# A change to a kernel

A Trainium2 kernel in raw Bass. Each change is traced through the code before it is run; then its result is given, and at the end why.

## The inputs

The reference program's inputs, by name, type and shape:

~~~text
L0_attn_x: float32 [4, 1024, 128]
L0_attn_Wq: float32 [128, 128]
L0_attn_Wk: float32 [128, 128]
L0_attn_Wv: float32 [128, 128]
L0_attn_Wo: float32 [128, 128]
L0_attn_W_down_kv: float32 [128, 32]
L0_attn_W_up_k: float32 [32, 128]
L0_attn_W_up_v: float32 [32, 128]
L0_ffn_w_router: float32 [128, 8]
L0_ffn_fc1_w: float32 [8, 128, 256]
L0_ffn_fc2_w: float32 [8, 128, 128]
L0_ffn_gate_w: float32 [128, 256]
L0_ffn_up_w: float32 [128, 256]
L0_ffn_down_w: float32 [256, 128]
~~~

## The kernel

This version passes the check below. Parts that the changes do not touch are left out, as marked.

~~~python
from contextlib import ExitStack
import numpy as np
import concourse.bass as bass
from concourse import mybir
F32 = mybir.dt.float32
F32R = mybir.dt.float32r
BF16 = mybir.dt.bfloat16
I32 = mybir.dt.int32
U32 = mybir.dt.uint32
ALU = mybir.AluOpType
ACT = mybir.ActivationFunctionType
AX_X = mybir.AxisListType.X
P = 128
HEADS = 16
HD = 8
CLAMP = 10000.0
DECAY_RATE = 0.01 * 0.01
EPS = 1e-5
SCORE_LIMIT = 40.0
SUM_LIMIT = 1e16
NPART = 2
GROUPS = [(0, 3, 0, 32), (3, 6, 32, 64), (6, 7, 64, 80)]
GROUP = GROUPS[-1][1]
BLOCKS = GROUPS[-1][3]
def shape_constants(S, D):
    pos = np.arange(S, dtype=np.float64) - S // 2
    rows = np.stack([np.exp(-DECAY_RATE * pos), np.exp(DECAY_RATE * pos)]).astype(np.float32)
    j, i = np.arange(P)[:, None].astype(np.float64), np.arange(P)[None, :].astype(np.float64)
    diag = np.exp(-2 * DECAY_RATE * np.maximum(j - i, 0.0))
    head_sum = np.zeros((P, 32))
    head_sum[np.arange(D), np.arange(D) // HD] = 1.0
    lane = np.tile(np.arange(8, dtype=np.float64), (P, 4))
    product = np.arange(P) // HD % (NPART * NPART)
    sign = -np.stack([product // NPART, product % NPART], axis=1)
    rows_of = [np.tril(np.ones((8, 8)), -1), np.tril(np.ones((GROUP, GROUP)), -1), P * np.arange(GROUP * 4), np.arange(BLOCKS)]
    pack = np.concatenate([np.eye(P), diag, head_sum, lane, np.triu(np.ones((P, P)), 1), np.ones((P, P))]
                          + [np.tile(r.reshape(1, -1), (P, 1)) for r in rows_of] + [sign], axis=1).astype(np.float32)
    c = np.arange(2 * S - P, dtype=np.float64)[None, :]
    band = np.exp(-DECAY_RATE * np.abs(c - j - (S - P))).astype(np.float32)
    return rows, pack, band
def block_kernel(nc, x, Wq, Wk, Wv, Wo, Wd, Wuk, Wuv, Wr, fc1, fc2, gate_w, up_w, down_w,
                 decay_rows, const_pack, decay_band, out):
    B, S, D = x.shape
    L = Wd.shape[1]
    E, _, F2 = fc1.shape
    F = F2 // 2
    NT = S // P
    HALF = S // 2
    CT = HALF // P
    NCH = B * 2
    QUADS = HEADS // 4
    NQ = NCH * QUADS
    TPC = QUADS * NT
    TILES = NCH * TPC
    NE = E + gate_w.shape[1] // F
    UB = 4
    UNITS = BLOCKS // UB
    HROWS = NPART * NPART * HD
    SCALE = float(np.float32(1.0) / (np.sqrt(np.float32(D)) + np.float32(1e-8)))
    NORM_LIMIT = (SCORE_LIMIT / SCALE) ** 2
    assert D == P and HEADS * HD == P and F == P and S == 1024 and NE == E + 2 and 4 * HROWS == P and E == 8
    for c0, c1, b0, b1 in GROUPS:
        assert (b1 - b0) * P >= 2 * HALF * (c1 - c0) + (E - 1) * (P - 1) and b0 % UB == b1 % UB == 0
    x_half = x.rearrange("b (h t p) d -> (b h) p t d", h=2, p=P)
    out_half = out.rearrange("b (h t p) d -> (b h) p t d", h=2, p=P)
    stack_dram = nc.dram_tensor("stack_dram", (2, NCH, HEADS * HROWS, 2 * HALF), F32, kind="Internal").ap()
    sorted_dram = nc.dram_tensor("sorted_dram", (BLOCKS * P, D), F32, kind="Internal").ap()
    result_dram = nc.dram_tensor("result_dram", (BLOCKS * P, D), F32, kind="Internal").ap()
    expert_dram = nc.dram_tensor("expert_dram", (E, P, 3 * F), F32, kind="Internal").ap()
    raw_dram = nc.dram_tensor("raw_dram", (2, P, S), F32, kind="Internal").ap()
    with ExitStack() as ctx:
        def sb(name, shape, dt=F32):
            return ctx.enter_context(nc.sbuf_tensor(name, shape, dt))
        def sem(name):
            return ctx.enter_context(nc.semaphore(name))
# ... lines 76 to 78 left out
        V = sb("V", [P, 2, NT, HEADS // 2, 3 * (HD + 1)])
# ... lines 80 to 120 left out
        before = cpk[:, 2 * P + 64:3 * P + 64]
# ... lines 122 to 124 left out
        def const_row(n):
            at[0] += n
            return cpk[:, at[0] - n:at[0]]
# ... lines 128 to 132 left out
        AHEAD = 4
# ... lines 134 to 145 left out
        YD, GD = len(y_blk), len(gathered)
# ... lines 147 to 158 left out
        ps = ctx.enter_context(nc.psum_tensor("ps", [P, 8, HALF], F32))
        bank = [ps[:, n, :] for n in range(8)]
        SLOTS, OUT_BANK, SIDE_BANK, BANKS = 3, 6, 7, 8
# ... lines 162 to 179 left out
        scores_ready, diag_done, exp_done, pv_done, o_evacuated = (sem(n) for n in (
            "scores_ready", "diag_done", "exp_done", "pv_done", "o_evacuated"))
        side_ready, side_kept = sem("side_ready"), sem("side_kept")
        chosen_ready, slots_ready = sem("chosen_ready"), sem("slots_ready")
        ring_ready, ring_by_dve, ring_by_act = sem("ring_ready"), sem("ring_by_dve"), sem("ring_by_act")
# ... lines 185 to 201 left out
        def crossing(c, kt):
            return kt // CT == c % 2
        crossings = [0]
        for n in range(2 * TILES):
            c, kt = n // 2 // TPC, n // 2 % NT
            crossings.append(crossings[-1] + crossing(c, kt))
        def side_places(c):
# ... lines 209 to 220 left out
            if c == 0:
                places.update({("v", 1): (1,), ("operand", 0): (2,), ("operand", 1): (3,), ("operand", 2): (4,), ("operand", 3): (5,),
                               ("operand", 4): (6,), ("k", 1): (7,), ("q", 1): (9,), ("xT", p): (11, 12), ("norm", 0): (13,), ("q", p): (14,),
                               ("k", p): (15, 16), ("v", p): (17, 18), ("norm", 1): (23,)})
            if c == NCH - 2:
                places["flag", 0] = (14,)
            gone = [n for n in places if n[0] in ("xT", "q", "k", "v", "norm") and p >= NCH and n[1] > 1
                    or n[0] in ("a", "wo", "x", "lg", "cnt") and d < 0 or n[0] == "cnt" and d >= GROUP or n[0] == "o" and n[1] < 0]
            for n in gone:
                del places[n]
            return dict(sorted(places.items(), key=lambda item: item[1]))
        def side_names(c):
            return list(side_places(c))
        numbers = {}
        for c in range(NCH):
            for name in side_names(c):
                numbers[name] = len(numbers) + 1
        SIDE_TOTAL = len(numbers)
        LAST = NCH - 1
        def piece(kind, *numbers):
            return [(kind,) + (n if isinstance(n, tuple) else (n,)) for n in numbers]
        work = piece("shared", 0) + piece("unit", *range(10)) + piece("shared", 1) + piece("unit", 10, 11) + piece("shared", 2)
        work += piece("unit", 12, 13) + piece("shared", 3) + piece("unit", 14, 15, 16) + piece("shared", 4) + piece("unit", 17, 18, 19)
        work += piece("shared", 5, 6) + piece("dense", *((LAST, e) for e in range(E))) + piece("shared", LAST)
        assert len(work) == UNITS + NCH + E * (NCH - GROUP) and [w[1] for w in work if w[0] == "unit"] == list(range(UNITS))
        FIRST_UNITS = GROUPS[0][3] // UB
        LAST_STEPS = {0: "o", 1: "a", 2: "wo", 6: "x", 8: "lg"}
        FINISH_AT = {0: (14, 15, 16), 1: (17, 18, 19), 2: (20, 21, 22), 3: (25, 26, 27), 4: (28, 29, 30), 5: (31, 32, 33), 6: (35, 36, 36), LAST: (36, 36, 36)}
        FINISH_ORDER = list(FINISH_AT)
        ROWS_AT = [22, 23, 31, 32, 35, 36, 36, 36]
        ring = {}
        def ring_names(k):
            names = []
            if k + 1 < len(work) and work[k + 1][0] == "unit":
                names += [("T",) + work[k + 1]]
            if k < len(work):
                w = work[k]
                for i in range(2 if w[0] == "shared" else 1):
                    names += [("p",) + w + (i,), ("g",) + w + (i,)]
            if k:
                names += [("dn",) + work[k - 1]]
            if k in LAST_STEPS:
                names += [("last", LAST_STEPS[k])]
            return names
        by_engine = {"dve": 0, "act": 0}
        for k in range(len(work) + 1):
            for name in ring_names(k):
                eng = "act" if name[0] in ("T", "p") or name[:2] == ("dn", "unit") else "dve"
                by_engine[eng] += 1
                ring[name] = (len(ring) + 1, eng, by_engine[eng])
        ring_order = list(ring)
        def fetch_after(c, i):
            n = [ring["dn", "unit", b1 // UB - 1][0] + (2 * CT * (c - c0) + i) * 3 // 2 for c0, c1, b0, b1 in GROUPS if c0 <= c < c1][0]
            k = FINISH_AT[c][0]
            return min(n, (ring[("g",) + work[k] + (0,)] if k < len(work) else ring[("dn",) + work[k - 1]])[0])
        def ring_bank(name):
            return bank[ring[name][0] % BANKS]
        pairs = [name[1:] for name in ring_order if name[0] == "p"]
        pair_no = {w: i for i, w in enumerate(pairs)}
        def pair_user(i):
            return ("dn",) + pairs[i][:-1]
        at = [0]
        def unit_weights(u):
            return w_first[u].rearrange("p (k n) -> p k n", k=UB) if u in w_first else wblk[u % AHEAD]
        def unit_rows(u):
            return x_first.get(u, x_blk[u % AHEAD])
        def small_tile(n, *dims):
            at[0] += n
            v = small[:, at[0] - n:at[0]]
            return v.rearrange("p (c k) -> p c k", c=CT) if dims else v
# ... lines 291 to 296 left out
        top_i = small_tile(CT * 8, 1).bitcast(U32)
        weights = [small_tile(CT * 8, 1) for _ in range(NCH - GROUP)]
        stats2 = [small_tile(CT * 6, 1) for _ in range(2)]
        w1, w2 = ([small_tile(CT) for _ in range(NCH)] for _ in range(2))
# ... lines 301 to 305 left out
        def quad(Q):
            return (0, 2, 1, 3)[Q % QUADS]
        OPERANDS = [(0, 0, 0), (1, 0, 0), (1, 0, 1), (0, 0, 1), (1, 1, 1)]
        OPERAND_BANKS = [7, 3, 2, 5, 4]
        def operand(Q, i):
            n, h, v = OPERANDS[i]
            return keys[:, Q, h, v, :] if n else queries[:, Q, v, :]
        def operand_weights(Q, i):
            return wide_w[:, Q, OPERANDS[i][0], :]
        def quad_columns(Q, w):
            return w[:, quad(Q) * 4 * HD:(quad(Q) + 1) * 4 * HD].rearrange("p (h d) -> p h d", h=4).unsqueeze(2).to_broadcast([P, 4, NPART * NPART, HD])
        def wide(Q, n):
            return wide_w[:, Q, n, :].rearrange("p (h i d) -> p h i d", h=4, i=NPART * NPART)
        def operand_x(i):
            n, h, v = OPERANDS[i]
            return x_scaled[2 * h + (v ^ n)]
        def stack_rows(n, p, i):
            return stack_dram[n, p].rearrange("(h i d) s -> i h d s", h=HEADS, i=NPART * NPART)[i]
        def stage_part(n, p, i):
            a = i // NPART if n == 0 else i % NPART
            return stage[:, p % 2, n, a, :, :].rearrange("r v s -> r (v s)").bitcast(F32)
        def tok(t):
            return slice(t * P, (t + 1) * P)
        def by_tile(v):
            return v.rearrange("p (t d) -> p t d", t=CT)
        PARTS = NPART * NPART * 16
        @block.sync
        def _(sp):
            def load_x(p):
                sp.dma_start(by_tile(x_tok[:, p % 2, :]), x_half[p]).then_inc(x_loaded[p % 2], 16)
            def load_res(d):
                if d >= 2:
                    sp.wait_ge(side_kept, numbers["wo", d - 2])
                sp.dma_start(by_tile(x_res[:, d % 2, :]), x_half[d]).then_inc(res_loaded[d % 2], 16)
            def load_quad(Q):
                c, g, u = Q // QUADS, quad(Q), Q % 2
                rows = slice(g * P, (g + 1) * P)
                near, far, v = c % 2, 1 - c % 2, 1 - c % 2
                sp.dma_start(keys[:, u, near, :, :].rearrange("r v s -> r (v s)").bitcast(F32),
                             stack_dram[1, c, rows, :]).then_inc(stack_loaded[u], 16)
                sp.dma_start(keys[:, u, far, v, :].bitcast(F32),
                             stack_dram[1, c // 2 * 2 + far, rows, v * HALF:(v + 1) * HALF]).then_inc(stack_loaded[u], 16)
                sp.dma_start(queries[:, u, :, :].rearrange("r v s -> r (v s)").bitcast(F32),
                             stack_dram[0, c, rows, :]).then_inc(stack_loaded[u], 16)
            def store_parts(n, p, s, cols=slice(0, 2 * HALF)):
                for i in range(NPART * NPART):
                    sp.dma_start(stack_rows(n, p, i)[:, :, cols], stage_part(n, p, i)[:, cols]).then_inc(s, 16)
# ... lines 353 to 368 left out
            def load_registers(n):
                for j in range(len(block_reg), min(len(block_reg) + n, BLOCKS)):
                    block_reg.append(sp.value_load(block_e[0:1, j:j + 1], min_val=0, max_val=E - 1))
            def load_rows(u):
                sp.dma_start(unit_rows(u).rearrange("p (k d) -> p k d", k=UB),
                             sorted_dram[u * HALF:(u + 1) * HALF, :].rearrange("(k p) d -> p k d", p=P)).then_inc(unit_rows_loaded[u % AHEAD], 16)
            def load_weights(u):
                if u >= AHEAD:
                    sp.wait_ge(ring_ready, ring["dn", "unit", u - AHEAD][0])
                for k in range(UB):
                    sp.dma_start(unit_weights(u)[:, k, :], expert_dram[bass.ds(block_reg[u * UB + k], 1), :, :].rearrange("o p n -> (o p) n")).then_inc(blocks_loaded[u % AHEAD], 16)
            block_reg = []
            for Q in range(NQ):
# ... lines 382 to 394 left out
                if Q == 1:
# ... lines 396 to 402 left out
                    sp.dma_start(sorted_dram.rearrange("(u p r) d -> p u (r d)", p=P, r=UB),
                                 y_pre[:, :].unsqueeze(1).to_broadcast([P, UNITS, HALF])).then_inc(rows_cleared, 16)
                if g == 0:
                    load_res(c)
# ... lines 407 to 412 left out
                if c == NCH - 1:
                    sp.wait_ge(slots_ready, 2)
                    load_registers(8)
                if g == 3 and c == NCH - 3:
# ... lines 417 to 422 left out
                    sp.dma_start(dn_sb[:, E:NE, :], down_w.rearrange("(j i) h -> i j h", j=2)).then_inc(s_experts, 16)
            sp.wait_ge(rows_sent[0], 2 * GROUPS[0][1] * CT * 16)
            sp.wait_ge(split_by_pool, 2 * NCH - 4)
            load_rows(0)
            load_rows(1)
            sp.wait_ge(experts_joined, 32)
            load_weights(0)
            sp.wait_ge(side_kept, numbers["v", LAST])
            load_rows(2)
            load_rows(3)
            load_weights(1)
            sp.wait_ge(scores_ready, 2 * TILES)
            load_weights(2)
            sp.wait_ge(pv_done, TILES)
            load_weights(3)
            sp.wait_ge(slots_ready, 2 * len(GROUPS))
            for u in range(UNITS):
                if u + AHEAD < UNITS:
# ... lines 441 to 474 left out
        def _(pool):
            links = [0]
            def link(ins):
                links[0] += 1
                ins.then_inc(pool_chain, 1)
                pool.wait_ge(pool_chain, links[0])
            def rest(ins):
                links[0] += 1
                ins.then_inc(pool_chain, 1)
            def split(n, p, v):
                h = p % 2
                src, tab = qk[:, h, n, :], rows_sb[:, v ^ n, h * HALF:(h + 1) * HALF]
                hi, lo = (stage[:, h, n, a, v, :] for a in range(NPART))
                rest(nc.gpsimd.tensor_tensor(hi, src, tab, ALU.mult))
                link(nc.gpsimd.tensor_tensor(pool_f[:, v, :], src, tab, ALU.mult))
                rest(nc.gpsimd.tensor_tensor(lo, pool_f[:, v, :], hi.bitcast(F32), ALU.subtract))
            def split_end():
                pool.wait_ge(pool_chain, links[0])
                pool.sem_inc(split_by_pool, 1)
            def square(n, p):
                src = qk[:, p % 2, n, :]
                return nc.gpsimd.tensor_tensor(squares[:, n, :], src, src, ALU.mult)
            def squares_of(p):
                if p:
                    pool.wait_ge(side_kept, numbers["norm", p - 1])
                rest(square(0, p))
                square(1, p).then_inc(squared, 1)
            def ln1_rows(d):
                pool.wait_ge(var_ready, d + 1)
                link(nc.gpsimd.tensor_tensor(rstd, var, mhalf, ALU.pow))
                rows = by_tile(xn[:, d, :])
                link(nc.gpsimd.tensor_tensor(rows, by_tile(y_pre[:, :]), mv[:, :, 0:1].to_broadcast([P, CT, P]), ALU.subtract))
                nc.gpsimd.tensor_tensor(rows, rows, rstd.unsqueeze(2).to_broadcast([P, CT, P]), ALU.mult).then_inc(xn_ready, 1)
            def ln2_powers(i, n):
                pool.wait_ge(var2_ready, i + n)
                cols = slice(CT * i, CT * (i + n))
                means = mv2_all.rearrange("p (c k) -> p c k", k=2)[:, cols, 0]
                link(nc.gpsimd.tensor_tensor(rstd2_all[:, cols], var2_all[:, cols], mhalf_wide[:, 0:CT * n], ALU.pow))
                nc.gpsimd.tensor_tensor(shift2_all[:, cols], means, rstd2_all[:, cols], ALU.mult).then_inc(rstd2_ready, n)
            def gap_power(d):
                pool.wait_ge(gap_ready, d + 1)
                nc.gpsimd.tensor_tensor(gexp, ebase, gap, ALU.pow).then_inc(gexp_ready, 1)
            def send(k, begun, n):
                for s in range(2):
                    if n > 0:
                        pool.wait_ge(begun, n + 2 * s)
                    pool.indirect_dma_start(out=sorted_dram, out_offset=bass.IndirectOffsetOnAxis(ap=slots[:, s, k:k + 1], axis=0),
                                            in_=xn[:, k // CT, tok(k % CT)], in_offset=None,
                                            bounds_check=BLOCKS * P - 1, oob_is_err=False).then_inc(rows_sent[[k < c1 * CT for c0, c1, b0, b1 in GROUPS].index(True)], 16)
            def fetch(c):
                rows = [b1 * P for c0, c1, b0, b1 in GROUPS if c0 <= c < c1][0]
                if c >= GD:
                    pool.wait_ge(combined, c - GD + 1)
                for t in range(CT):
                    for s in range(2):
                        pool.wait_ge(ring_ready, fetch_after(c, 2 * t + s))
                        pool.indirect_dma_start(out=gathered[c % GD][:, s, tok(t)], out_offset=None, in_=result_dram[0:rows, :],
                                                in_offset=bass.IndirectOffsetOnAxis(ap=slots[:, s, c * CT + t:c * CT + t + 1], axis=0),
                                                bounds_check=rows - 1, oob_is_err=False).then_inc(results_gathered[c % GD], 16)
            nc.gpsimd.memset(mhalf_wide, -0.5).then_inc(consts_done, 1)
            nc.gpsimd.memset(ebase, float(np.e)).then_inc(consts_done, 1)
            def first_parts(n, p, triangles):
                for v in triangles:
                    split(n, p, v)
                pool.wait_ge(pool_chain, links[0])
                pool.sem_inc(first_split, 1)
            pool.wait_ge(s_wq, 16)
            for Q in range(2):
                nc.gpsimd.tensor_copy(wide(Q, 0), quad_columns(Q, Wq_sb)).then_inc(weights_wide, 1)
            pool.wait_ge(fold_copied, 3)
            nc.gpsimd.tensor_copy(wide(1, 1), quad_columns(1, wfold[:, 2, :])).then_inc(weights_wide, 1)
            pool.wait_ge(s_rows, 32)
            pool.wait_ge(first_kept, 3)
            first_parts(1, 0, (0, 1))
            pool.wait_ge(first_kept, 4)
            first_parts(0, 0, (0, 1))
            pool.wait_ge(side_kept, numbers["k", 1])
            first_parts(1, 1, (1,))
            squares_of(0)
            first_parts(1, 1, (0,))
            pool.wait_ge(side_kept, numbers["q", 1])
            first_parts(0, 1, (0, 1))
            squares_of(1)
            pool.wait_ge(consts_done, 3)
            for c in range(NCH):
                d, p = c - 1, c + 2
                if c == NCH - 1:
                    pool.wait_ge(slots_ready, 3)
                    for k in range(12, 15):
                        send(k, exp_done, 2 * (TPC * c + 4 + 2 * (k - 12)))
                if c == NCH - 2:
                    for k in range(2, 10):
                        send(k, exp_done, 2 * (TPC * c + 2 * k - 3))
                if p < NCH:
                    pool.wait_ge(side_kept, numbers["q", p])
                    if p < 4:
                        pool.wait_ge(first_stored, 3 * PARTS)
                    if p == 3:
                        pool.wait_ge(second_stored, 2 * PARTS)
                    elif p >= 4:
                        pool.wait_ge(parts_stored[p % 2], (p // 2 - 1) * 2 * PARTS)
                    split(0, p, 0)
                    split(0, p, 1)
                    split_end()
                    pool.wait_ge(side_kept, numbers["k", p])
                    squares_of(p)
                if d >= 0:
                    ln1_rows(d)
                if c == NCH - 2:
                    for k in range(10, 12):
                        send(k, exp_done, 2 * (TPC * c + 2 * k - 1))
                if c == NCH - 1:
                    for k in range(15, 19):
                        send(k, exp_done, 2 * (TPC * c + 12 + 2 * (k - 15)))
                if p < NCH:
                    split(1, p, 0)
                    split(1, p, 1)
                    split_end()
                if d >= 0:
                    gap_power(d)
                if c == NCH - 1:
                    for k in range(19, 24):
                        send(k, exp_done, 2 * (TPC * c + 21 + 2 * (k - 19)))
                if c == NCH - 3:
                    pool.wait_ge(rows_cleared, 16)
                    pool.wait_ge(slots_ready, 1)
                    for k in range(2):
                        send(k, exp_done, 2 * (TPC * c + 28 + 2 * k))
            pool.wait_ge(slots_ready, 5)
            for k in range(24, 28):
                send(k, exp_done, 2 * (TILES - 1) if k == 24 else 0)
            ln1_rows(LAST)
            gap_power(LAST)
            def units_stored(n):
                for buf in range(YD):
                    pool.wait_ge(results_stored[buf], 16 * len(range(buf, n, YD)))
            for c in range(GROUP):
                for c0, c1, b0, b1 in GROUPS:
                    if c == c0:
                        units_stored(b1 // UB)
                fetch(c)
                if c in (2, 5, 6):
                    ln2_powers({2: 0, 5: 2, 6: 4}[c], 2)
            pool.wait_ge(side_kept, numbers["flag", 0])
            fits = pool.value_load(flag[0:1, 0:1], min_val=0, max_val=P)
            ln2_powers(NCH - 2, 2)
            with pool.If(fits < P):
                pool.wait_ge(fast_over, 1)
                for d in range(NCH):
                    pool.wait_ge(gf_dve, 28 * d + 2)
                    nc.gpsimd.tensor_tensor(rstd, var, mhalf, ALU.pow).then_inc(gf_pool, 1)
                    pool.wait_ge(gf_dve, 28 * d + 5)
                    nc.gpsimd.tensor_tensor(gexp, ebase, gap, ALU.pow).then_inc(gf_pool, 1)
                    pool.wait_ge(gf_dve, 28 * d + 27)
                    nc.gpsimd.tensor_tensor(rstd2[0], var2[0], mhalf, ALU.pow).then_inc(gf_pool, 1)
        @block.scalar
        def _(act):
            act.dma_start(Wkv_sb[:, 0, :], Wk).then_inc(s_wkv, 16)
            act.dma_start(Wkv_sb[:, 1, :], Wv).then_inc(s_wkv, 16)
            act.dma_start(Wd_sb[:, :], Wd).then_inc(s_wkv, 16)
            act.dma_start(Wu_sb[:, 0, :], Wuk).then_inc(s_wkv, 16)
            act.dma_start(Wu_sb[:, 1, :], Wuv).then_inc(s_wkv, 16)
            act.dma_start(Wq_sb[:, :], Wq).then_inc(s_wq, 16)
            def keep_fold(k, dst, src):
                act.wait_ge(fold_done, k)
                nc.scalar.activation(dst, src, ACT.Copy).then_inc(fold_copied, 1)
            def keep_xT(h):
                act.wait_ge(first_turned, h + 1)
                nc.scalar.activation(xT[:, h, :], bank[h], ACT.Copy).then_inc(first_kept, 1)
            def round_operand(i):
                act.wait_ge(first_made, i + 1)
                nc.scalar.activation(operand(0, i), bank[OPERAND_BANKS[i]], ACT.Copy).then_inc(first_rounded, 1)
            def keep_first(k, n):
                act.wait_ge(first_ready, k)
                nc.scalar.activation(qk[:, 0, n, :], bank[k - 1], ACT.Copy).then_inc(first_kept, 1)
# ... lines 650 to 663 left out
            def exponential(n):
                m, j, s = n // 2, n % 2, n % SLOTS
                if m >= 3 and j == 0:
                    act.wait_ge(pv_done, m - 2)
                if crossing(m // TPC, m % NT):
                    act.wait_ge(diag_done, crossings[n + 1])
                else:
                    act.wait_ge(scores_ready, n + 1)
                nc.scalar.activation(probs[:, m % 3, 2 * j:2 * j + 2, :], ps[:, 2 * s:2 * s + 2, :], ACT.Exp, scale=SCALE).then_inc(exp_done, 1)
            for n in range(2 * TILES):
                exponential(n)
            def rows_out(i):
                c = FINISH_ORDER[i]
                act.wait_ge(rstd2_ready, i + 1)
                for t in range(CT):
                    last = nc.scalar.activation(acc[c][:, tok(t)], acc[c][:, tok(t)], ACT.Identity, bias=shift2[c][:, t:t + 1], scale=rstd2[c][:, t:t + 1])
                last.then_inc(out_ready, 1)
            def load_rows(u):
                for n, (c0, c1, b0, b1) in enumerate(GROUPS):
                    if n and u * UB == b0:
                        act.wait_ge(rows_sent[n], 2 * (c1 - c0) * CT * 16)
                act.dma_start(unit_rows(u).rearrange("p (k d) -> p k d", k=UB),
                              sorted_dram[u * HALF:(u + 1) * HALF, :].rearrange("(k p) d -> p k d", p=P)).then_inc(unit_rows_loaded[u % AHEAD], 16)
            def store_results(u):
                act.wait_ge(ring_by_act, ring["dn", "unit", u][2])
                act.dma_start(result_dram[u * HALF:(u + 1) * HALF, :].rearrange("(k p) d -> p k d", p=P),
                              y_blk[u % YD].rearrange("p (k d) -> p k d", k=UB)).then_inc(results_stored[u % YD], 16)
            act.wait_ge(pv_done, TILES)
            rows_done, unstored = 0, None
            for name in ring_order:
                while ring[name][0] > ring[("dn",) + work[ROWS_AT[rows_done] - 1]][0]:
                    rows_out(rows_done)
                    rows_done += 1
                number, eng, count = ring[name]
                if eng != "act":
                    continue
                act.wait_ge(ring_ready, number)
                if name[0] == "T":
                    nc.scalar.activation(xT_blk[:, name[2] % 2, :], ring_bank(name), ACT.Copy).then_inc(ring_by_act, 1)
                    u = name[2] + AHEAD
                    if u < UNITS:
                        load_rows(u)
                elif name[0] == "p":
                    i = pair_no[name[1:]]
                    if i >= 3:
                        act.wait_ge(ring_by_dve, ring[("g",) + pairs[i - 3]][2])
                    nc.scalar.activation(silu[:, i % 3, :], ring_bank(name), ACT.Silu).then_inc(ring_by_act, 1)
                else:
                    u = name[2]
                    if u >= YD:
                        act.wait_ge(results_stored[u % YD], 16 * (u // YD))
                    nc.scalar.activation(y_blk[u % YD], ring_bank(name), ACT.Copy).then_inc(ring_by_act, 1)
                if unstored is not None:
                    store_results(unstored)
                unstored = name[2] if name[:2] == ("dn", "unit") else None
            for i in range(rows_done, NCH):
                rows_out(i)
            act.wait_ge(side_kept, numbers["flag", 0])
            fits = act.value_load(flag[0:1, 0:1], min_val=0, max_val=P)
            with act.If(fits < P):
                act.wait_ge(fast_over, 1)
                for b in range(B):
                    with act.Fori(0, HEADS * NT) as n:
                        act.wait_ge(g_chain, n * 9 + (b * HEADS * NT * 9 + 7))
                        nc.scalar.activation(g_probs, g_scores, ACT.Exp, bias=g_stat[:, 0:1],
                                             accum_out=g_stat[:, 1:2]).then_inc(g_act, 1)
                    for d in (2 * b, 2 * b + 1):
                        for e in range(NE):
                            act.wait_ge(gf_pe, 24 * d + 5 + 2 * e)
                            nc.scalar.activation(silu[:, 0, :], bank[0], ACT.Silu).then_inc(gf_act, 1)
        @block.tensor
        def _(pe):
            mm = nc.tensor.matmul
            def turn(dst, src, tiles=range(CT)):
                for t in tiles:
                    last = nc.tensor.transpose(dst[:, tok(t)], src[:, tok(t)], ident)
                return last
            def first_operand(i):
                mm(bank[OPERAND_BANKS[i]], operand_weights(0, i), operand_x(i), start=True, stop=True).then_inc(first_made, 1)
# ... lines 743 to 773 left out
            def scores(n):
# ... lines 775 to 783 left out
                if n >= SLOTS:
                    pe.wait_ge(exp_done, n - SLOTS + 1)
                cut = min(max(kt * P - c % 2 * HALF, 0), HALF)
                for v, lo, hi in ((1, 0, cut), (0, cut, HALF)):
# ... lines 788 to 794 left out
            def outputs(m):
# ... lines 796 to 801 left out
                if kt == 0 and half == 0 and Q:
                    pe.wait_ge(o_evacuated, Q // 2)
                pe.wait_ge(exp_done, 2 * m + 2)
                for i in range(4):
                    last = mm(bank[OUT_BANK][32 * i:32 * i + 2 * (HD + 1), :],
# ... lines 807 to 810 left out
            def side(name):
                count[0] += 1
                assert numbers[name] == count[0], name
                if count[0] > 1:
                    pe.wait_ge(side_kept, count[0] - 1)
                return bank[SIDE_BANK]
            def out_project(dst, tiles=range(CT)):
                for t in tiles:
                    last = mm(dst[:, tok(t)], aT[:, tok(t)], Wo_sb[:, :], start=True, stop=True)
                return last
            def route(dst, d, tiles=range(CT)):
                for t in tiles:
                    last = mm(dst[:, t * E:(t + 1) * E], xnT[:, d, tok(t)], Wr_sb[:, :], start=True, stop=True)
                return last
# ... lines 825 to 884 left out
            def place(name):
# ... lines 886 to 888 left out
                if ring_count[0] <= BANKS:
# ... lines 890 to 893 left out
                    else:
                        pe.wait_ge(exp_done, 2 * TILES)
                else:
                    number, eng, k = ring[ring_order[ring_count[0] - 1 - BANKS]]
                    pe.wait_ge(ring_by_act if eng == "act" else ring_by_dve, k)
                return bank[n]
            def turn_block(u):
                dst = place(("T", "unit", u))
                pe.wait_ge(unit_rows_loaded[u % AHEAD], 16 * (u // AHEAD + 1))
                turn(dst, unit_rows(u)).then_inc(ring_ready, 1)
            def up(w, i, k):
                dst = place(("pg"[k],) + w + (i,))
                if w[0] == "unit":
                    u = w[1]
                    pe.wait_ge(ring_by_act, ring["T", "unit", u][2])
                    pe.wait_ge(blocks_loaded[u % AHEAD], UB * 16 * (u // AHEAD + 1))
                    for b in range(UB):
                        last = mm(dst[:, tok(b)], unit_weights(u)[:, b, k * F:(k + 1) * F], xT_blk[:, u % 2, tok(b)], start=True, stop=True)
                else:
# ... lines 913 to 915 left out
                    last = mm(dst, up_sb[:, e, k * F:(k + 1) * F], xnT[:, c, :], start=True, stop=True)
                last.then_inc(ring_ready, 1)
            def down(w):
                dst = place(("dn",) + w)
                hids = [hid[:, i % 4, :] for i, pair in enumerate(pairs) if pair[:-1] == w]
                pe.wait_ge(ring_by_dve, ring[("g",) + w + (len(hids) - 1,)][2])
                for t in range(CT):
# ... lines 923 to 926 left out
                    else:
                        mm(dst[:, tok(t)], hids[0][:, tok(t)], dn_sb[:, E, :], start=True, stop=False)
                        last = mm(dst[:, tok(t)], hids[1][:, tok(t)], dn_sb[:, E + 1, :], start=False, stop=True)
                last.then_inc(ring_ready, 1)
            def last_step(k):
                what = LAST_STEPS[k]
# ... lines 933 to 945 left out
                else:
                    pe.wait_ge(ring_by_dve, ring["last", "x"][2])
                    last = route(dst, LAST)
                last.then_inc(ring_ready, 1)
            pe.wait_ge(s_experts, 5 * 16)
            for k in range(len(work) + 1):
# ... lines 952 to 1021 left out
        def _(dve):
# ... lines 1023 to 1025 left out
            def rest(ins):
                links[0] += 1
                ins.then_inc(dve_chain, 1)
            def link(ins):
                rest(ins)
                dve.wait_ge(dve_chain, links[0])
            def keep_values(p, src):
                for half in range(2):
                    rest(copy(V[:, p // 2 % 2, CT * (p % 2):CT * (p % 2 + 1), :, 2 * half * (HD + 1):2 * half * (HD + 1) + HD],
                              src.rearrange("r (t w k d) -> r w t k d", t=CT, w=2, k=HEADS // 2)[:, half]))
                return nc.vector.bn_stats(vstat[:, p, :], src)
# ... lines 1037 to 1048 left out
            def scale_x(h, k):
                dve.wait_ge(first_kept, h + 1)
                tt(x_scaled[2 * h + k], xT[:, h, :], rows_sb[:, k, h * HALF:(h + 1) * HALF], ALU.mult).then_inc(scaled, 1)
            def second_parts(dst, src, i):
                return stt(dst, dst.bitcast(F32), sign[:, OPERANDS[i][0]:OPERANDS[i][0] + 1], src, ALU.mult, ALU.add)
            def first_operand(i):
                dve.wait_ge(first_rounded, i + 1)
                second_parts(operand(0, i), bank[OPERAND_BANKS[i]], i).then_inc(first_operands, 1)
# ... lines 1057 to 1062 left out
            def taken(name):
                count[0] += 1
                assert numbers[name] == count[0], name
                dve.wait_ge(side_ready, count[0])
                return bank[SIDE_BANK]
            def keep(name, dst):
                copy(dst, taken(name)).then_inc(side_kept, 1)
# ... lines 1070 to 1082 left out
            def aggregate(st, m, v, s, negated=None):
                for t in range(CT):
                    last = nc.vector.bn_aggr(m[:, t, :], st[:, t, :])
                link(last)
                if negated is not None:
                    link(ts(negated, negated, -1.0, None, ALU.mult))
                ts(v, m[:, :, 1], EPS, None, ALU.add).then_inc(s, 1)
            def statistics(src, st, m, v, s, negated=None):
                for t in range(CT):
                    last = nc.vector.bn_stats(st[:, t, :], src[:, tok(t)])
                link(last)
                aggregate(st, m, v, s, negated)
            def normal_rows(dst, src, m, r):
                for t in range(CT):
                    last = ts(dst[:, tok(t)], src[:, tok(t)], m[:, t, 0:1], r[:, t:t + 1], ALU.subtract, ALU.mult)
                return last
            def add_residual(src, d):
                dve.wait_ge(res_loaded[d % 2], 16 * (d // 2 + 1))
                if d:
                    dve.wait_ge(xn_ready, d)
                return tt(y_pre[:, :], src, x_res[:, d % 2, :], ALU.add)
            def keep_logits(b):
                return copy(logits, b[:, 0:CT * E].rearrange("t (c e) -> t c e", c=CT))
            def route_first():
                for t in range(CT):
                    last = nc.vector.max(top8[:, t, :], logits[:, t, :])
                link(last)
                return tt(gap, top8[:, :, 1], top8[:, :, 0], ALU.subtract)
            def route_lanes(d):
                for t in range(CT):
                    last = nc.vector.max_index(top_i[:, t, :], top8[:, t, :], logits[:, t, :])
                link(last)
                link(copy(idx_f, top_i))
                lanes = lane8.rearrange("t (c e) -> t c e", c=CT)
                for s in range(2):
                    rest(tt(onehot[:, s, d, :, :], lanes, idx_f[:, :, s:s + 1].to_broadcast([P, CT, E]), ALU.is_equal))
                dve.wait_ge(dve_chain, links[0])
            def route_weights(d):
                link(ts(w2[d], gexp, 1.0, None, ALU.add))
                link(nc.vector.reciprocal(w1[d], w2[d]))
                link(tt(w2[d], gexp, w1[d], ALU.mult))
            def route_dense(d, wts):
                rest(tt(eq1, onehot[:, 0, d, :, :], w1[d].unsqueeze(2).to_broadcast([P, CT, E]), ALU.mult))
                link(tt(eq2, onehot[:, 1, d, :, :], w2[d].unsqueeze(2).to_broadcast([P, CT, E]), ALU.mult))
                return tt(wts, eq1, eq2, ALU.add)
            def choose(d):
                link(tt(running[:, 1:CT + 1, :], onehot[:, 0, d, :, :], onehot[:, 1, d, :, :], ALU.add))
                for t in range(2, CT):
                    link(tt(running[:, t, :], running[:, t, :], running[:, t - 1, :], ALU.add))
                tt(running[:, CT, :], running[:, CT, :], running[:, CT - 1, :], ALU.add).then_inc(chosen_ready, 1)
# ... lines 1133 to 1135 left out
            def order_counts(c0, c1):
                n = c1 - c0
                totals, off = counts[:, c0:c1, CT, :], chunk_off_all[:, c0:c1, :]
                r = room[:, 0:n * E * n].rearrange("p (c e k) -> p c e k", c=n, e=E)
                earlier = before_c.rearrange("p (c k) -> p c k", c=GROUP)[:, c0:c1, c0:c1]
                link(tt(r, totals.rearrange("p k e -> p e k").unsqueeze(1).to_broadcast([P, n, E, n]),
                        earlier.unsqueeze(2).to_broadcast([P, n, E, n]), ALU.mult))
                link(reduce(off, r, AX_X, ALU.add))
                link(tt(total, off[:, n - 1, :], totals[:, n - 1, :], ALU.add))
            def order_blocks(c0, c1):
                n, off = c1 - c0, chunk_off_all[:, c0:c1, :]
                r = room[:, 0:E * n * 4].rearrange("p (e k) -> p e k", e=E)
                link(tt(r, total.unsqueeze(2).to_broadcast([P, E, n * 4]), steps[:, 0:n * 4].unsqueeze(1).to_broadcast([P, E, n * 4]), ALU.is_gt))
                link(reduce(blocks, r, AX_X, ALU.add))
                r = room[:, 0:E * E].rearrange("p (e k) -> p e k", e=E)
                link(tt(r, blocks.unsqueeze(1).to_broadcast([P, E, E]), before_e.rearrange("p (e k) -> p e k", e=E), ALU.mult))
                link(reduce(first_block, r, AX_X, ALU.add))
                rest(tt(past, first_block, blocks, ALU.add))
                link(stt(off, first_block.unsqueeze(1).to_broadcast([P, n, E]), float(P), off, ALU.mult, ALU.add))
            def order_rows(c0, c1, b0):
                n, off = c1 - c0, chunk_off_all[:, c0:c1, :]
                places = counts[:, c0:c1, 0:CT, :]
                link(tt(places, places, off.unsqueeze(2).to_broadcast([P, n, CT, E]), ALU.add))
                r = room[:, 0:2 * n * CT * E].rearrange("p (s c t e) -> p s c t e", s=2, c=n, t=CT)
                for s in range(2):
                    rest(tt(r[:, s], places, onehot[:, s, c0:c1, :, :], ALU.mult))
                dve.wait_ge(dve_chain, links[0])
                f = f_blocks[:, 0:2 * n * CT]
                link(reduce(f, room[:, 0:2 * n * CT * E].rearrange("p (k e) -> p k e", e=E), AX_X, ALU.add))
                ts(slots[:, :, c0 * CT:c1 * CT], f.rearrange("p (s k) -> p s k", s=2), float(b0 * P), None, ALU.add).then_inc(slots_ready, 1)
            def order_experts(b0, b1):
                n = b1 - b0
                r = room[:, 0:n * E].rearrange("p (k e) -> p k e", e=E)
                link(tt(r, past.unsqueeze(1).to_broadcast([P, n, E]), block_no[:, 0:n].unsqueeze(2).to_broadcast([P, n, E]), ALU.is_le))
                link(reduce(f_blocks[:, 0:n], r, AX_X, ALU.add))
                ts(block_e[:, b0:b1], f_blocks[:, 0:n], float(E - 1), None, ALU.min).then_inc(slots_ready, 1)
            def keep_norms(p):
                b = taken(("norm", p))
                rest(nc.vector.reduce_max(nmax[:, 0, p:p + 1], b[0:64, :], AX_X))
                nc.vector.reduce_sum(nmax[:, 1, p:p + 1], b[0:64, :], AX_X).then_inc(side_kept, 1)
# ... lines 1176 to 1188 left out
            def fix_diagonal(n):
                m, s = n // 2, n % SLOTS
                c, kt = m // TPC, m % NT
                if not crossing(c, kt):
                    return
                dve.wait_ge(scores_ready, n + 1)
                d = ps[:, 2 * s:2 * s + 2, tok(kt % CT)]
                tt(d, d, diag_fix.unsqueeze(1).to_broadcast([P, 2, P]), ALU.mult).then_inc(diag_done, 1)
            def evacuate(R):
                dve.wait_ge(pv_done, 2 * NT * (R + 1))
                copy(osb[:, R % 2, :], bank[OUT_BANK]).then_inc(o_evacuated, 1)
# ... lines 1200 to 1293 left out
            def from_ring(name):
                number, eng, k = ring[name]
                dve_count[0] += 1
                assert (eng, k) == ("dve", dve_count[0]), name
                dve.wait_ge(ring_ready, number)
                return ring_bank(name)
            def hidden(w):
                i = pair_no[w]
                b = from_ring(("g",) + w)
                dve.wait_ge(ring_by_act, ring[("p",) + w][2])
                if i >= 4:
                    dve.wait_ge(ring_ready, ring[pair_user(i - 4)][0])
                tt(hid[:, i % 4, :], silu[:, i % 3, :], b, ALU.mult).then_inc(ring_by_dve, 1)
            def add_down(w):
                b = from_ring(("dn",) + w)
                c = w[1]
                if w[0] == "shared":
                    if c >= GROUP:
                        dve.wait_ge(ring_by_dve, ring["dn", "dense", c, E - 1][2])
                    tt(acc[c], b, xn[:, c, :] if c < GROUP else acc[c], ALU.add).then_inc(ring_by_dve, 1)
                    return
                e = w[2]
# ... lines 1316 to 1321 left out
            def last_step(k):
# ... lines 1323 to 1328 left out
                elif what == "wo":
                    add_residual(b, LAST).then_inc(ring_by_dve, 1)
                    dve.wait_ge(ring_by_dve, ring["last", "wo"][2])
                    statistics(y_pre[:, :], stats, mv, var, var_ready)
                elif what == "x":
                    copy(xnT[:, LAST, :], b).then_inc(ring_by_dve, 1)
                else:
                    keep_logits(b).then_inc(ring_by_dve, 1)
# ... lines 1337 to 1343 left out
            def combine(c, s):
                if s == 0:
                    dve.wait_ge(results_gathered[c % GD], 2 * CT * 16 * (c // GD + 1))
                    dve.wait_ge(ring_by_dve, ring["dn", "shared", c][2])
                for t in range(CT):
                    last = stt(acc[c][:, tok(t)], gathered[c % GD][:, s, tok(t)], (w1, w2)[s][c][:, t:t + 1], acc[c][:, tok(t)], ALU.mult, ALU.add)
                if s == 0:
                    rest(last)
                    half_summed[c] = links[0]
                else:
                    last.then_inc(combined, 1)
            half_summed = {}
            def ln2_statistics(c):
                assert FINISH_ORDER[finished[0]] == c
                finished[0] += 1
                statistics(acc[c], stats2[finished[0] % 2], mv2[c], var2[c], var2_ready, mv2[c][:, :, 0])
            for k in range(len(work) + 1):
# ... lines 1361 to 1367 left out
                for c, steps_at in FINISH_AT.items():
# ... lines 1369 to 1373 left out
                    if steps_at[2] == k:
                        if c < GROUP:
                            dve.wait_ge(combined, c + 1)
                        else:
                            dve.wait_ge(ring_by_dve, ring["dn", "shared", c][2])
                        ln2_statistics(c)
            dve.wait_ge(side_kept, numbers["flag", 0])
# ... lines 1381 to 1403 left out
                                def g_link(ins):
                                    k[0] += 1
                                    ins.then_inc(g_chain, 1)
                                    dve.wait_ge(g_chain, n * 9 + (base * 9 + 1 + k[0]))
# ... lines 1408 to 1456 left out
_INS = ["L0_attn_x", "L0_attn_Wq", "L0_attn_Wk", "L0_attn_Wv", "L0_attn_Wo", "L0_attn_W_down_kv", "L0_attn_W_up_k",
        "L0_attn_W_up_v", "L0_ffn_w_router", "L0_ffn_fc1_w", "L0_ffn_fc2_w", "L0_ffn_gate_w", "L0_ffn_up_w", "L0_ffn_down_w"]
def kernel(**inputs):
# ... lines 1460 to 1465 left out
    for name, a in [(n, inputs[n]) for n in _INS] + list(consts.items()):
        a = np.ascontiguousarray(a)
        arrays[f"in_{name}"] = a
        args.append(nc.dram_tensor(f"in_{name}", a.shape, mybir.dt.from_np(a.dtype), kind="ExternalInput").ap())
    out = nc.dram_tensor("out_0", shape, F32, kind="ExternalOutput").ap()
# ... lines 1471 to 1474 left out
~~~

## The check

Each version is built for the chip and then run in the instruction-level simulator with its race detector on. The run must end, and the outputs must be finite and agree with the reference within bounds. A version can fail by a data race, a semaphore race, a deadlock, NaN or inf, wrong values, a read of memory that it has not written, or a refusal by the build. The simulator fills memory that was never written with NaN and refuses most reads of bytes that still belong to an earlier tile.

## Change 1, to the kernel above

~~~diff
--- before.py
+++ after.py
@@ -19,7 +19,7 @@
 SCORE_LIMIT = 40.0
 SUM_LIMIT = 1e16
 NPART = 2
-GROUPS = [(0, 3, 0, 32), (3, 6, 32, 64), (6, 7, 64, 80)]
+GROUPS = [(0, 3, 0, 32), (3, 7, 32, 72)]
 GROUP = GROUPS[-1][1]
 BLOCKS = GROUPS[-1][3]
 def shape_constants(S, D):
@@ -239,15 +239,15 @@
         LAST = NCH - 1
         def piece(kind, *numbers):
             return [(kind,) + (n if isinstance(n, tuple) else (n,)) for n in numbers]
-        work = piece("shared", 0) + piece("unit", *range(10)) + piece("shared", 1) + piece("unit", 10, 11) + piece("shared", 2)
-        work += piece("unit", 12, 13) + piece("shared", 3) + piece("unit", 14, 15, 16) + piece("shared", 4) + piece("unit", 17, 18, 19)
+        work = piece("shared", 0) + piece("unit", *range(8)) + piece("shared", 1, 2) + piece("unit", 8, 9) + piece("shared", 3)
+        work += piece("unit", 10, 11, 12) + piece("shared", 4) + piece("unit", *range(13, UNITS))
         work += piece("shared", 5, 6) + piece("dense", *((LAST, e) for e in range(E))) + piece("shared", LAST)
         assert len(work) == UNITS + NCH + E * (NCH - GROUP) and [w[1] for w in work if w[0] == "unit"] == list(range(UNITS))
         FIRST_UNITS = GROUPS[0][3] // UB
         LAST_STEPS = {0: "o", 1: "a", 2: "wo", 6: "x", 8: "lg"}
-        FINISH_AT = {0: (14, 15, 16), 1: (17, 18, 19), 2: (20, 21, 22), 3: (25, 26, 27), 4: (28, 29, 30), 5: (31, 32, 33), 6: (35, 36, 36), LAST: (36, 36, 36)}
+        FINISH_AT = {0: (14, 15, 16), 1: (17, 18, 19), 2: (20, 21, 22), 3: (28, 29, 30), 4: (33, 33, 33), LAST: (34, 34, 34), 5: (34, 34, 34), 6: (34, 34, 34)}
         FINISH_ORDER = list(FINISH_AT)
-        ROWS_AT = [22, 23, 31, 32, 35, 36, 36, 36]
+        ROWS_AT = [22, 23, 31, 32, 34, 34, 34, 34]
         ring = {}
         def ring_names(k):
             names = []
@@ -558,10 +558,6 @@
             pool.wait_ge(consts_done, 3)
             for c in range(NCH):
                 d, p = c - 1, c + 2
-                if c == NCH - 1:
-                    pool.wait_ge(slots_ready, 3)
-                    for k in range(12, 15):
-                        send(k, exp_done, 2 * (TPC * c + 4 + 2 * (k - 12)))
                 if c == NCH - 2:
                     for k in range(2, 10):
                         send(k, exp_done, 2 * (TPC * c + 2 * k - 3))
@@ -583,27 +579,27 @@
                 if c == NCH - 2:
                     for k in range(10, 12):
                         send(k, exp_done, 2 * (TPC * c + 2 * k - 1))
-                if c == NCH - 1:
-                    for k in range(15, 19):
-                        send(k, exp_done, 2 * (TPC * c + 12 + 2 * (k - 15)))
                 if p < NCH:
                     split(1, p, 0)
                     split(1, p, 1)
                     split_end()
                 if d >= 0:
                     gap_power(d)
-                if c == NCH - 1:
-                    for k in range(19, 24):
-                        send(k, exp_done, 2 * (TPC * c + 21 + 2 * (k - 19)))
                 if c == NCH - 3:
                     pool.wait_ge(rows_cleared, 16)
                     pool.wait_ge(slots_ready, 1)
                     for k in range(2):
                         send(k, exp_done, 2 * (TPC * c + 28 + 2 * k))
-            pool.wait_ge(slots_ready, 5)
-            for k in range(24, 28):
-                send(k, exp_done, 2 * (TILES - 1) if k == 24 else 0)
-            ln1_rows(LAST)
+            pool.wait_ge(slots_ready, 3)
+            first = GROUPS[0][1] * CT
+            for k in range(first, GROUP * CT):
+                i = 2 * (k - first)
+                if i < 8:
+                    send(k, exp_done, 2 * (TPC * LAST + 24 + i) if i >= 4 else 0)
+                else:
+                    send(k, ring_ready, (i - 8) // 2)
+                if k == first + 9:
+                    ln1_rows(LAST)
             gap_power(LAST)
             def units_stored(n):
                 for buf in range(YD):
@@ -613,11 +609,11 @@
                     if c == c0:
                         units_stored(b1 // UB)
                 fetch(c)
-                if c in (2, 5, 6):
-                    ln2_powers({2: 0, 5: 2, 6: 4}[c], 2)
+                if c in (2, 4, 6):
+                    ln2_powers(c - 2, 3 if c == 6 else 2)
             pool.wait_ge(side_kept, numbers["flag", 0])
             fits = pool.value_load(flag[0:1, 0:1], min_val=0, max_val=P)
-            ln2_powers(NCH - 2, 2)
+            ln2_powers(NCH - 1, 1)
             with pool.If(fits < P):
                 pool.wait_ge(fast_over, 1)
                 for d in range(NCH):
@@ -701,7 +697,7 @@
                 if name[0] == "T":
                     nc.scalar.activation(xT_blk[:, name[2] % 2, :], ring_bank(name), ACT.Copy).then_inc(ring_by_act, 1)
                     u = name[2] + AHEAD
-                    if u < UNITS:
+                    if u < UNITS and not FIRST_UNITS <= u < FIRST_UNITS + AHEAD:
                         load_rows(u)
                 elif name[0] == "p":
                     i = pair_no[name[1:]]
@@ -713,6 +709,9 @@
                     if u >= YD:
                         act.wait_ge(results_stored[u % YD], 16 * (u // YD))
                     nc.scalar.activation(y_blk[u % YD], ring_bank(name), ACT.Copy).then_inc(ring_by_act, 1)
+                if name == ("p", "shared", 1, 1):
+                    for u in range(FIRST_UNITS, FIRST_UNITS + AHEAD):
+                        load_rows(u)
                 if unstored is not None:
                     store_results(unstored)
                 unstored = name[2] if name[:2] == ("dn", "unit") else None
~~~

### Trace

1. Hunks in order.
- `GROUPS` goes from three groups to two, (0,3,0,32) and (3,7,32,72). BLOCKS drops from 80 to 72 and UNITS from 20 to 18. `sorted_dram`, `result_dram`, `room`, `f_blocks`, `block_e`, `rows_sent` and `slots_ready` counts follow.
- `work`, `FINISH_AT` and `ROWS_AT` are reordered. This renumbers the ring, and LAST now finishes before 5 and 6.
- Pool's sends for k = 12..27 move into one loop, paced by `exp_done` then `ring_ready`, with `ln1_rows(LAST)` inside it.
- `ln2_powers` batches become (0,2), (2,2), (4,3), (7,1).
- ACT's `load_rows` for units 8..11 moves from T of units 4..7 to after `("p","shared",1,1)`.

2. Capacity. Group 0: 32*128 = 4096 against 2*512*3 + 7*127 = 3961. Group 1: 40*128 = 5120 against 4096 + 889 = 4985. Both hold, and 32 and 72 divide by 4. One expert gets at most 4*512 = 2048 rows, or 16 blocks, and `steps[:, 0:n * 4]` has 16 entries. The assert passes.

3. Work list. shared0 is 0; units 0..7 are 1..8; shared 1,2 are 9,10; units 8,9 are 11,12; shared3 is 13; units 10..12 are 14..16; shared4 is 17; units 13..17 are 18..22; shared 5,6 are 23,24; dense is 25..32; shared7 is 33. The length is 34 = 18+8+8.

4. Ring numbers. k=0 gives T u0 = 1 through last o = 6. k=1: T u1 = 7, dn sh0 = 10, last a = 11. k=2 ends with wo = 16. k=6 ends with x = 33. k=8 has dn u6 = 40 and lg = 41. k=9: p sh1 42 and 44, g 43 and 45, dn u7 = 46. k=10: T u8 = 47, dn sh1 = 52. dn u17 = 106 at k=23, dn dense7 = 140, dn sh7 = 141.

5. Are all rows sent once? k = 0,1, then 2..9, then 10,11, then 12..27. `rows_sent[0]` reaches 12*2*16 = 384, SP's threshold `2 * GROUPS[0][1] * CT * 16`. `rows_sent[1]` reaches 16*2*16 = 512, ACT's `2 * (c1 - c0) * CT * 16`. Both counts are full totals, so partial DMA completions cannot satisfy them, which is what the Trainium skill's page on DMA (completion counts) asks.

6. Are slots ready? `order_rows` and `order_experts` each add 1 per group, so value 3 means the group 1 rows. Pool waits for 3 before k=12, and SP's `2 * len(GROUPS)` is 4. The removed waits for 3 (old group 1) and 5 are covered by this one. The DVE caller of these helpers is left out.

7. Pacing. k=14 waits for 2*(224+28) = 504, then 506; k=15 for 508, then 510; 2*TILES = 512, so these are reachable. k=16 has n=0. k=17 waits for ring 1 and 3. k=21 waits for 5 and 7, then `ln1_rows(LAST)` needs `var_ready` 8, made by DVE after wo (16). k=27 waits for 11 and 13. x at 33 follows.

8. Does ACT's block on `rows_sent[1]` close a cycle? ACT reaches it after its p at ring 44, with that `ring_by_act` increment already issued. Pool needs only ring 13 and DVE's work after ring 16, both earlier. `gap_power(LAST)` comes after the sends. PE waits at T u8 (47) for the load. No edge returns to ACT.

9. Slots for units 8..11. Is x_blk still being read? T u4..u7 are 21, 25, 29, 34, and ACT has waited `ring_ready` beyond 34 before loading. `unit_rows_loaded[0]` for u8 needs 48, and units 0, 4, 8 give it. T u8 then loads 12, T u13 loads 17. Every unit is loaded once and in slot order.

10. hid and silu with adjacent shared 1 and 2. Pairs: sh1 is 10,11; sh2 is 12,13; u8 is 14. g of pair 13 waits for user 9, dn u7 = 46, against its own 51. g of pair 14 is 55 and waits for dn sh1 = 52. Every waited number precedes the waiter, so the rotation holds.

11. Fetches. c=0 starts at 46. c=3: 106..116. c=4: 118..128, below g sh7 0 = 137. c=5: 130..140. c=6 is capped at 141. `units_stored(18)` needs unit 17 stored; ACT stores it after its next name, p sh6 at 107. That does not wait on fetch(3). Rows_out(0) and (1), at ring above 101, need `ln2_powers(0, 2)`, which precedes `units_stored(18)`.

12. Later finishes. `ln2_powers(2, 2)` follows fetch(4), which needs ring 128 and `var2_ready` 4 from c=3 at k=30. ACT's rows_out(2) blocks only after ring 132. DVE combines 4 at k=33, and its fetch needs only 128. `fetch(6)` needs 141, and nothing up to 141 needs chunk 6. At k=34 LAST, 5, 6 finish, so `ln2_powers(4, 3)` has count 7 after 5, and the last call has 8. If `gathered` holds two buffers or more, `combined` closes as well. Rows_out(4..7) run after the ring loop. No cycle is found.

13. Is the new finish order matched by columns? `ln2_powers` uses `CT * i` by position, while `rows_out` reads `rstd2[c]` and `shift2[c]` with `c = FINISH_ORDER[i]`. The old order was the identity. Were the lists indexed by chunk, `ln2_powers(4, 3)` would read chunk 6's variance too early. Their definitions are left out. `FINISH_ORDER` and the assert in `ln2_statistics` show an order meant to vary, but do not settle the mapping. This stays open.

14. Operand widths. `mhalf_wide[:, 0:CT * n]` now takes 12 columns, formerly 8. `order_experts` takes 320 columns of `room`, formerly 256, and 40 of `f_blocks`. `order_rows` takes 256 and 32. These tile sizes are left out, so a fixed size smaller than these would be a build refusal; no printed line shows one. `const_pack`, `sorted_dram` and `result_dram` are sized from BLOCKS.

15. Earlier shared pieces. acc[1] and acc[2] are now written after unit 7, at ring 52 and 56. T u8 at 47 already implies that all sends landed, so xn is not being read by a scatter that matters here. Where acc lies is left out, as is SP's output order.

16. Weighing. No certain fault appears: totals, slots and waits agree. The riskiest new access is ACT's batched load of units 8..11, closed by `act.wait_ge(rows_sent[n], 2 * (c1 - c0) * CT * 16)`. What remains is the unseen column mapping and the unseen widths. The forecast is a pass, with moderate confidence.

Verdict before the run: it passes the check (chance of passing: 69 in 100).

### Result

The version passed the check. It also gave the right result on a Trainium2 chip.

## Why change 1 passed

A near version deadlocked:

~~~text
DeadlockException: Deadlock detected!
simulate(): machine quiescent with 21 timeline(s) still parked — deadlock:
  Core 0: ACT waits for PL, PL waits for PE, PE waits for DVE, DVE waits for ACT.
  The program has branches, so an instruction said to be still to come may never run.
  Core 0: ACT is stuck at I-3700 (DMACopy, kernel.py:681): rows_sent1 (Sem110) is 432 and must be >= 512. PL I-2022 (DMACopy, kernel.py:521) would add 16, but comes 1 instruction after I-2021, where PL is stuck; 4 more instructions would add to it.
[cut]
~~~

From that version to this one:

~~~diff
--- before.py
+++ after.py
@@ -598,5 +598,5 @@
                     send(k, exp_done, 2 * (TPC * LAST + 24 + i) if i >= 4 else 0)
                 else:
-                    send(k, ring_ready, (i - 8) * 3 // 2)
+                    send(k, ring_ready, (i - 8) // 2)
                 if k == first + 9:
                     ln1_rows(LAST)
@@ -698,5 +698,5 @@
                     nc.scalar.activation(xT_blk[:, name[2] % 2, :], ring_bank(name), ACT.Copy).then_inc(ring_by_act, 1)
                     u = name[2] + AHEAD
-                    if u < UNITS:
+                    if u < UNITS and not FIRST_UNITS <= u < FIRST_UNITS + AHEAD:
                         load_rows(u)
                 elif name[0] == "p":
@@ -710,4 +710,7 @@
                         act.wait_ge(results_stored[u % YD], 16 * (u // YD))
                     nc.scalar.activation(y_blk[u % YD], ring_bank(name), ACT.Copy).then_inc(ring_by_act, 1)
+                if name == ("p", "shared", 1, 1):
+                    for u in range(FIRST_UNITS, FIRST_UNITS + AHEAD):
+                        load_rows(u)
                 if unstored is not None:
                     store_results(unstored)
~~~

The easiest place to break is the loop between ACT's load of units 8..11 and Pool's last scatters. `load_rows(8)` waits for `rows_sent[1]` at 512, the full count of 32 scatters, and Pool paces the last 22 of those scatters on `ring_ready`, which PE raises only while ACT and DVE drain the ring.

In the near version ACT loaded unit 8 straight after T of unit 4, ring 21. PE could then post up to 27. Ring 28, dn of unit 3, needs DVE's g at 23, and DVE needs ACT's p at 22, behind the blocked load. Pool's `(i - 8) * 3 // 2` gives 27 at k = 25, and the second scatter waits for 29. By then 26 + 1 = 27 scatters had gone: 27 * 16 = 432, and 5 were missing. The message prints exactly this: 432 against 512, and ACT, PL, PE, DVE in a circle.

Here `send(k, ring_ready, (i - 8) // 2)` tops out at 11 + 2 = 13, and the load comes after `("p", "shared", 1, 1)`, ring 44. Either edit alone would open this circle: pace 13 lies below 27, and even the old top, 33 + 2 = 35, lies below 44 (not run separately). The deciding rule comes from the code: each wait must be reachable without what its waiter holds back.

The trace in hindsight. The forecast was right. Step 8 decided it, with steps 4 and 7 giving its numbers: load after ring 44, Pool pace up to 13, DVE's work after ring 16; all recount correctly.

Step 11 is false in "rows_out(0) and (1), at ring above 101": `ROWS_AT` 23 puts rows_out(1) above 106, and only rows_out(0) comes above 101. Its conclusion stands, since `ln2_powers(0, 2)` precedes `units_stored(18)` either way.

Steps 13 and 14 left open the column mapping and the tile widths, whose definitions are not printed. Step 6 rested on the left-out caller, step 12 on the size of `gathered`, step 15 on the place of `acc`. The pass settles these for this version.

To carry over. When a change moves a DMA wait on an engine that also drains a ring, and paces the producers of that wait on the ring, compute the highest ring number the others can reach with that engine stopped there and compare it with the highest number the producers wait for.
